# A change to a kernel

A Trainium2 kernel in raw Bass. Each change is traced through the code before it is run; then its result is given, and at the end why.

## The inputs

From the reference program:

~~~python
kernel_name = 'mk_adaln_d1_jaxref_r4_22f9aa'
~~~

The reference program's inputs, by name, type and shape:

~~~text
L0_attn_x: float32 [2, 1024, 512]
L0_attn_Wq: float32 [512, 512]
L0_attn_Wk: float32 [32, 512]
L0_attn_Wv: float32 [32, 512]
L0_attn_Wo: float32 [512, 512]
L0_attn_w_pre: float32 [512]
L0_attn_w_qn: float32 [32]
L0_attn_w_kn: float32 [32]
L0_ffn_router_weight: float32 [64, 512]
L0_ffn_e_bias: float32 [64]
L0_ffn_w_gate: float32 [64, 512, 176]
L0_ffn_w_up: float32 [64, 512, 176]
L0_ffn_w_down: float32 [64, 176, 512]
L0_ffn_sh_gate: float32 [512, 176]
L0_ffn_sh_up: float32 [512, 176]
L0_ffn_sh_down: float32 [176, 512]
L0_c: float32 [2, 512]
L0_wmod: float32 [512, 3072]
~~~

## The kernel

This version passes the check below. Parts that the changes do not touch are left out, as marked.

~~~python
import concourse.bass as bass
from concourse import mybir
from contextlib import ExitStack
B, S, D = 2, 1024, 512
H, HD = 16, 32
P = 128
NTOK = B * S
TPB = S // P
NT = NTOK // P
KC = D // P
GH = 4
NG = H // GH
# ... lines 13 to 19 stand in the diff
IA = 112
IB = EI - IA
NSH = NTOK // CAP
TPF = 2
NF = NT // TPF
RING = 3
SERIAL = 4
ROUND = 6
ROUNDS = (E - 2) // ROUND
CW = 256
CT = CW // P
CPB = S // CW
NCHUNK = NTOK // CW
QK = 3 * HD + 2
RT = 4
XT = 4
ROUTES = ((0, 4), (4, 4), (8, 4), (12, 2), (14, 2))
NR = len(ROUTES)
# ... lines 38 to 42 left out
CLOSE = NCHUNK - 1
C_ID = 0
C_COS = P
# ... lines 46 to 62 stand in the diff
            return ctx.enter_context(nc.semaphore(name))
        def sb(where, name, shape, dt=f32):
            return where.enter_context(nc.sbuf_tensor(name, shape, dt))
        xres = sb(ctx, "xres", [P, NT, D])
        con = sb(ctx, "con", [P, NCONST])
        mods = sb(ctx, "mods", [P, 3, B, D])
        mcol = sb(ctx, "mcol", [P, 2, KC, B])
        ident_b = sb(ctx, "ident_b", [P, P], bf16)
        bias_b = sb(ctx, "bias_b", [P, P], bf16)
        upper_b = sb(ctx, "upper_b", [P, P], bf16)
# ... lines 73 to 79 stand in the diff
        wo = sb(ctx, "wo", [P, KC, D])
        mv = sb(ctx, "mv", [P, NT, 2])
        ve = sb(ctx, "ve", [P, NT])
        rstd = sb(ctx, "rstd", [P, NT])
        center = sb(ctx, "center", [P, NT])
        att = ExitStack()
# ... lines 86 to 115 left out
        ex = sb(att, "ex", [P, RT, E])
# ... lines 117 to 133 left out
        sel = sb(att, "sel", [P, RT, E])
        sel_b = sb(att, "sel_b", [P, RT, E], bf16)
        selsum = sb(att, "selsum", [P, E])
        wts = sb(att, "wts", [P, RT, E])
# ... lines 138 to 144 stand in the diff
        kT = sb(att, "kT", [P, B, S], f32r)
        v_sb = sb(att, "v_sb", [P, B, TPB, HD])
# ... lines 147 to 151 left out
        rstd2 = sb(att, "rstd2", [P, 2])
        oms = sb(att, "oms", [P, CT])
        orstd = sb(att, "orstd", [P, 2, CT])
        ssq = sb(att, "ssq", [P, H + 1])
        ms = sb(att, "ms", [P, H + 1])
        rr = sb(att, "rr", [P, H + 1])
# ... lines 158 to 165 stand in the diff
        acc_a = sb(fin_a, "acc_a", [P, NF, TPF, D])
        fin_a.close()
# ... lines 168 to 193 left out
        slots = sb(moe, "slots", [P, E * HALVES], i32)
        weight = sb(moe, "weight", [P, E * HALVES])
        moe.close()
        ps = ctx.enter_context(nc.psum_tensor("ps", [P, 8, 512], f32))
        def pair(n):
            return ps[:, 2 * n:2 * n + 2, :]
        ga, sbias, cscale = (mods[:, n, :, :] for n in range(3))
        ident = con[:, C_ID:C_ID + P]
# ... lines 202 to 221 stand in the diff
        s_xg = [sem(f"s_xg{r}") for r in range(RING)]
        s_eg = [sem(f"s_eg{r}") for r in range(RING)]
        s_added = [sem(f"s_added{p}") for p in range(2)]
        s_acc_a = [sem(f"s_acc_a{c}") for c in range(NF)]
        s_acc_b = [sem(f"s_acc_b{c}") for c in range(NF)]
        s_out = sem("s_out")
        s_silu, s_first, s_firstv, s_cols, s_mod, s_modv, s_ready = (sem("s_" + n) for n in (
            "silu", "first", "firstv", "cols", "mod", "modv", "ready"))
        s_zero = sem("s_zero")
        s_rows, s_rows_out, s_gates = sem("s_rows"), sem("s_rows_out"), sem("s_gates")
        (s_var, s_rstd, s_xn, s_xT, s_hT, s_q, s_qk, s_square, s_rope, s_ms, s_rr, s_parts, s_pack, s_packT, s_mm,
         s_max, s_nmax, s_st, s_qT) = (sem("s_" + n) for n in (
             "var", "rstd", "xn", "xT", "hT", "q", "qk", "square", "rope", "ms", "rr", "parts", "pack", "packT", "mm",
             "max", "nmax", "st", "qT"))
        s_sc, s_exp, s_mask, s_pv, s_on, s_div = (sem("s_" + n) for n in ("sc", "exp", "mask", "pv", "on", "div"))
        s_rec, s_t2, s_hi2 = (sem("s_" + n) for n in ("rec", "t2", "hi2"))
# ... lines 238 to 247 stand in the diff
            "guh", "gul", "dh", "dl", "shh", "shl"))
        s_fin = sem("s_fin")
        s_yfree = sem("s_yfree")
        s_step = sem("s_step")
# ... lines 252 to 262 left out
        S_BANK, PV_BANK, Z_BANK, MAX_BANK, T_BANK = 0, 2, 3, 4, 7
        MAX_BANKS = 3
# ... lines 265 to 273 left out
        def pieces_at(i, h):
# ... lines 275 to 279 left out
            found = [(h + h // k, h, 1, 0, 512)]
# ... lines 281 to 283 left out
        def max_view(n, heads, width):
            bank = ps[:, MAX_BANK + n % MAX_BANKS, :].rearrange("p (a k) -> p a k", a=heads)
# ... lines 286 to 290 left out
        def steps_at(m, lag=0):
            found = []
# ... lines 293 to 306 left out
        def unit_bank(n):
            bank = S_BANK + n % 2 if wide_units(n) < 0 else (S_BANK, S_BANK + 1, MAX_BANK, MAX_BANK + 1)[wide_units(n) % 4]
            return ps[:, bank, :].rearrange("p (a k) -> p a k", a=2)
        MOD_AT = list(range(-H // 2, H // 2))
# ... lines 311 to 319 stand in the diff
            begin = (NT, NT + 2)[r - 2] * H + (6, -2)[r - 2]
# ... lines 321 to 328 stand in the diff
            return Z_BANK if q < CLOSE else T_BANK
        def tile_bank(t):
            return {CT * CLOSE - 1: T_BANK, CT * CLOSE + 1: MAX_BANK + 1}.get(t, Z_BANK)
        AT = {"normalise": -42, "turn_x": -38, "modulate": -37, "project_kv": -28, "project_q": -26,
# ... lines 333 to 344 left out
        def due(m, part, steps=1):
            found = [(*divmod(m - AT[part] - n, H), n) for n in range(steps)]
# ... lines 347 to 349 left out
        def tile_due(m, part, steps=1):
            found = []
            for q in range(CLOSE):
                tables = (FIRST_AT, SECOND_AT) if q < CLOSE - 1 else (CLOSE_FIRST_AT, CLOSE_SECOND_AT)
                for j, table in enumerate(tables):
                    n = m - finish(q) - table[part]
                    if 0 <= n < steps:
                        found.append((CT * q + j, n))
            return found
        def gate_bank(n, p):
            return 0 if isinstance(n, int) and n < RING else p
        block = ctx.enter_context(nc.Block())
        @block.sync
        def _(sp):
            sp.dma_start(ct_s[:, :, :], c_t).then_inc(s_ct, 16)
            wv = wmod.rearrange("(c p) n -> p c n", p=P)
# ... lines 366 to 373 left out
            for k in range(2):
                cols = slice(2 * k * D, 2 * (k + 1) * D)
                sp.dma_start(wmod_b[:, :, cols], wv[:, :, 2 * D:6 * D][:, :, cols]).then_inc(s_rows_in[k], 16)
            for c in range(TPB // XT, NT // XT):
# ... lines 378 to 384 stand in the diff
            for b in range(B):
                sp.dma_start(mods[:, :, b, :], rows_dram[b, 0:3 * D].rearrange("(n d) -> n d", d=D).unsqueeze(0)
                             .to_broadcast([P, 3, D])).then_inc(s_gates, 16)
# ... lines 388 to 393 left out
            sp.dma_start(h2_dram[NTOK:NTOK + EXTRA, :].rearrange("(t p) n -> p t n", p=P),
                         zeros[:, 0:D + E].unsqueeze(1).to_broadcast([P, EXTRA // P, D + E])).then_inc(s_init, 16)
            for p in range(2):
                sp.dma_start(acc_dram[p].rearrange("(t p) n -> p t n", p=P),
                             zeros[:, 0:D].unsqueeze(1).to_broadcast([P, (NTOK + EXTRA) // P, D])).then_inc(s_init, 16)
            def load_shared(n):
                for p in range(2):
                    sp.wait_ge(s_h2_out[p], 16 * (n + 1))
                for h in range(HALVES):
                    sp.dma_start(xg[n % RING][:, h, 0:D], h2_dram[n * CAP + h * P:n * CAP + (h + 1) * P, 0:D])\
                      .then_inc(s_xg[n % RING], 16)
# ... lines 405 to 445 left out
            sp.wait_ge(s_added[0], 16 * HALVES * adds_before(E, 0))
            for c in range(NF):
                sp.dma_start(acc_a[:, c, :, :], av[0][:, TPF * c:TPF * c + TPF, :]).then_inc(s_acc_a[c], 16)
            sp.wait_ge(s_added[1], 16 * HALVES * adds_before(E, 1))
# ... lines 450 to 452 left out
        @block.gpsimd
# ... lines 454 to 467 stand in the diff
                pool.wait_ge(s_var, k + 1)
                inv_sqrt(rstd[:, tiles], ve[:, tiles], STATS[k][1] - STATS[k][0])
                pool.drain()
                pool.tensor_tensor(center[:, tiles], center[:, tiles], rstd[:, tiles], ALU.mult).then_inc(s_rstd, 1)
# ... lines 472 to 476 left out
            def tile_rstd(t):
                slot = t % 2
                pool.wait_ge(s_var2, t + 1)
                inv_sqrt(rstd2[:, slot:slot + 1], ve2[:, slot:slot + 1], 1).then_inc(s_rstd2, 1)
            def causal(q, g, kt):
                n = step_of(q, g, kt)
                pool.wait_ge(s_exp, 2 * n + 2)
                at = first_query(q, kt)
# ... lines 485 to 487 left out
            def row_rms(q):
                pool.wait_ge(s_oms, q + 1)
                inv_sqrt(orstd[:, q % 2, :], oms[:, :], CT).then_inc(s_orstd, 1)
            for m in range(FIRST * H, END):
# ... lines 492 to 498 left out
                for tile, _ in due(m, "head_rms"):
# ... lines 500 to 528 stand in the diff
                r = (e + NSH) % RING
                pool.wait_ge(s_xd, e + NSH - RING + 1)
                for h in range(HALVES):
                    at = e * HALVES + h
                    pool.indirect_dma_start(
                        out=xg[r][:, h, :], out_offset=None, in_=h2_dram,
                        in_offset=bass.IndirectOffsetOnAxis(ap=slots[:, at:at + 1], axis=0)).then_inc(s_eg[r], 16)
            def add_rows(e):
                a = accumulator(e)
                if e >= 2:
                    pool.wait_ge(s_added[accumulator(e - 2)], 16 * HALVES * adds_before(e - 1, accumulator(e - 2)))
                pool.sem_inc(s_yfree, 1)
                if e and accumulator(e - 1) == a:
                    pool.wait_ge(s_added[a], 16 * HALVES * adds_before(e, a))
                pool.wait_ge(s_ya, e + NSH + 1)
                pool.wait_ge(s_yd, e + NSH + 1)
                for h in range(HALVES):
                    at = e * HALVES + h
                    pool.indirect_dma_start(
                        out=acc_dram[a], out_offset=bass.IndirectOffsetOnAxis(ap=slots[:, at:at + 1], axis=0),
                        in_=y[e % 2][:, h, :], in_offset=None, compute_op=ALU.add).then_inc(s_added[a], 16)
# ... lines 550 to 556 left out
        def _(act):
            act.dma_start(con[:, :], consts).then_inc(s_con, 16)
            act.dma_start(wkv[:, :, :], wkv_t).then_inc(s_wkv, 16)
            act.dma_start(mask_s[:, :], masks).then_inc(s_small, 16)
            act.dma_start(wqn_s[:, :], w_qn.unsqueeze(0).to_broadcast([P, HD])).then_inc(s_small, 16)
            act.dma_start(wkn_s[:, :], w_kn.unsqueeze(0).to_broadcast([P, HD])).then_inc(s_small, 16)
# ... lines 563 to 569 stand in the diff
                act.wait_ge(s_xT, t + 1)
# ... lines 571 to 578 left out
            def key_value_out(t):
# ... lines 580 to 584 left out
                act.activation(v_sb[:, b, i, :], ps[:, T_BANK, HD:2 * HD], ACT.Copy).then_inc(s_kve, 1)
# ... lines 586 to 622 left out
            def stack_out(t, q4):
# ... lines 624 to 629 left out
                at = t % CT * P
# ... lines 631 to 642 left out
            def copy_out(q, g):
# ... lines 644 to 652 left out
                act.activation(total, total, ACT.Exp, scale=-1.0).then_inc(s_rec, 1)
            def rows_T(t):
                if t:
                    act.wait_ge(s_lg, t)
                act.wait_ge(s_h2t, t + 1)
                act.activation(h2T[:, :, :], ps[:, tile_bank(t), :].rearrange("p (c t) -> p c t", t=P), ACT.Copy)\
                   .then_inc(s_h2T, 1)
            def logits_out(t):
# ... lines 661 to 663 left out
                act.wait_ge(s_lg, t + 1)
                act.activation(ex[:, t - ROUTES[r][0], :], ps[:, tile_bank(t), 0:E], ACT.Exp, scale=-1.0).then_inc(s_ex, 1)
            def store_rows(t):
                act.wait_ge(s_h2, t + 1)
                act.dma_start(h2_dram[t * P:(t + 1) * P, 0:D], h2[:, t % 2, :]).then_inc(s_h2_out[t % 2], 16)
            def store_weights(r):
                begin, n = ROUTES[r]
# ... lines 671 to 676 stand in the diff
                act.activation(sh_gu_hi[:, :, :].rearrange(flat), sh_gu[:, :, :].rearrange(flat), ACT.Copy).then_inc(s_shh, 1)
            def shared_down_hi():
                act.activation(sh_d_hi[0:IA, 0, :], sh_d[:, 0, :], ACT.Copy)
                act.activation(sh_d_hi[0:IB, 1, :], sh_d[0:IB, 1, :], ACT.Copy).then_inc(s_shh, 1)
            act.add_instruction(mybir.InstLoadActFuncSet(name=nc.get_next_instruction_name(), act_func_set_id=LN_EXP_SET))
            for m in range(FIRST * H, END):
# ... lines 683 to 705 left out
                for t, _ in tile_due(m, "rows"):
# ... lines 707 to 712 stand in the diff
                    shared_down_hi()
                if m == route_at(3, ROUTED - 1):
                    store_weights(3)
            def rows_hi(n, p):
                hold(act, s_gu, n + 1)
                act.wait_ge(s_T, n + 3)
                act.activation(x_hi[p][:, :, :].rearrange(flat), pair(0).rearrange(flat), ACT.Copy).then_inc(s_xa, 1)
            def gates(n, p):
# ... lines 721 to 723 left out
                act.activation(gact_b[p][:, :], ps[0:IB, 4 + gate_bank(n, p), 0:CAP], ACT.Silu).then_inc(s_act, 1)
            def hidden_hi(n, p):
                hold(act, s_dn, n + 1)
                act.wait_ge(s_hidden, n + 3)
# ... lines 728 to 743 left out
            def step(n, p):
                gates(n + 1, 1 - p)
                rows_hi(n + 2, p)
# ... lines 747 to 752 stand in the diff
            gates(0, 0)
# ... lines 754 to 758 left out
            step(0, 0)
# ... lines 760 to 765 stand in the diff
            down_hi(0, 0, 1)
            step(NSH - 1, 1)
            def weighted(e, p):
                hold(act, s_yfree, e + 1)
                hold(act, s_dn, e + NSH + 3)
                act.activation(y[p][:, 0, :], ps[:, 6, :], ACT.Copy,
                               scale=weight[:, ds(e * HALVES, 1)]).then_inc(s_ya, 1)
# ... lines 773 to 789 left out
        def _(pe):
# ... lines 791 to 875 left out
            def values(q, g, k):
# ... lines 877 to 883 left out
                for at in (0, CW):
                    for kt in (2 * k, 2 * k + 1):
                        off = first_query(q, kt)
                        for j in range(GH):
                            last = pe.matmul(ps[HD * j:HD * j + HD, PV_BANK, at + off:at + CW],
                                             v_sb[:, b, kt, :] if at == 0 else ones[:, :],
                                             probs[:, (n + kt % 2) % PROBS, j, off:CW], start=(kt == 0 and at == 0),
                                             stop=(kt == keys(q) - 1 and at == CW))
                last.then_inc(s_pv, 1)
            def gram(q):
# ... lines 894 to 899 stand in the diff
                        last = pe.matmul(ps[:, gram_bank(q), j * P:(j + 1) * P], rows_q, rows_q, start=(g == 0),
                                         stop=(g == NG - 1))
                last.then_inc(s_oss, 1)
            def out_project(t, half):
                q, j = divmod(t, CT)
                if half == 0 and j == 0:
                    pe.wait_ge(s_oms, q + 1)
                if half == 0 and t == CT * CLOSE - 1:
                    pe.wait_ge(s_qT, NT * NG)
                elif half == 0 and j and q < CLOSE:
                    pe.wait_ge(s_ex, t)
# ... lines 911 to 913 left out
                if half:
                    last.then_inc(s_at, 1)
            def turn(t):
# ... lines 917 to 922 stand in the diff
            def logits(t):
                pe.wait_ge(s_h2T, t + 1)
                for cc in range(KC):
                    last = pe.matmul(ps[:, tile_bank(t), 0:E], h2T[:, cc, :], rw[:, cc, :], start=(cc == 0), stop=(cc == KC - 1))
                last.then_inc(s_lg, 1)
            def count(r):
                pe.wait_ge(s_sel, r + 1)
                if r < 2:
                    pe.wait_ge(s_atd, RT * (r + 1) + 1)
                elif r == 2:
# ... lines 933 to 938 stand in the diff
                    dst = ps[:, COUNT_BANK[r], i * E:(i + 1) * E]
                    pe.matmul(dst, ones_b[:, :], seen_b[:, :], start=True, stop=False)
                    for before in range(i):
# ... lines 942 to 947 stand in the diff
                last = pe.matmul(ps[0:B, n, :], silu_c[:, k, :], wmod_b[:, k, n * D:(n + 1) * D], start=(k == 0),
# ... lines 949 to 953 left out
            for m in range(2):
                pe.wait_ge(s_firstv, m + 1)
                for cc in range(KC):
                    col = (m * KC + cc) * B
# ... lines 958 to 962 left out
            for m in range(FIRST * H, END):
                t, h = divmod(m, H)
                if m == H:
                    pe.wait_ge(s_late, 80)
# ... lines 967 to 988 left out
                for tile, _ in due(m, "pack_keys"):
# ... lines 990 to 995 stand in the diff
                    out_project(tile, half)
# ... lines 997 to 1003 left out
            def turn_rows(n, r, arrived, loads):
# ... lines 1005 to 1007 left out
                for cc in range(KC):
                    for h in range(HALVES):
                        col = (cc % 2) * CAP + h * P
                        last = pe.transpose(ps[:, cc // 2, col:col + P], xg[r][:, h, cc * P:(cc + 1) * P], ident)
                last.then_inc(s_T, 1)
            def up_parts(n, p):
                bank = gate_bank(n, p)
# ... lines 1015 to 1018 left out
            def products(to, k, p, w_hi, w_lo):
                dst, col, wide = to
                w, rows_t = ((w_hi, x_hi[p]), (w_lo, x_hi[p]), (w_hi, x_lo[p]))[k]
                for cc in range(KC):
                    last = pe.matmul(dst, w[:, cc, col:col + wide], rows_t[:, cc, :],
                                     start=(k == 0 and cc == 0), stop=(k == 2 and cc == KC - 1))
                return last
            def up_first(n, p, w_hi, w_lo):
                both, gate, upper = up_parts(n, p)
                pe.wait_ge(s_hidden, n + 2 if isinstance(n, int) and n < RING else n + 1)
                pe.wait_ge(s_xa, n + 1)
                for to in (both, gate):
                    for k in range(2):
                        products(to, k, p, w_hi, w_lo)
            def up_second(n, p, w_hi, w_lo):
# ... lines 1034 to 1058 left out
            def turn_shared(n):
                turn_rows(n, n % RING, s_xg, n // RING + 1)
            a, b = CT * CLOSE, CT * CLOSE + 1
# ... lines 1062 to 1070 stand in the diff
            up_second(0, 0, sh_gu_hi, sh_gu_lo)
            logits(a)
# ... lines 1073 to 1075 left out
            up_first(1, 1, sh_gu_hi, sh_gu_lo)
            logits(b)
            up_second(1, 1, sh_gu_hi, sh_gu_lo)
            up_third(1, 1, sh_gu_hi, sh_gu_lo)
            turn_shared(2)
            pe.wait_ge(s_posr, 4)
            down(0, 0, sh_d_hi, sh_d_lo)
            up(2, 0, sh_gu_hi, sh_gu_lo)
            count(4)
            turn_shared(3)
            down(1, 1, sh_d_hi, sh_d_lo)
            pe.wait_ge(s_posr, 5)
            for n in range(2, NSH - 2):
# ... lines 1089 to 1094 stand in the diff
            def expert_down(e, p):
                pe.wait_ge(s_dl, e + 1)
# ... lines 1097 to 1116 left out
        def _(dve):
# ... lines 1118 to 1127 left out
            def end_statistics(k):
                begin, end = STATS[k]
# ... lines 1130 to 1157 left out
            def modulation_row(n):
                dve.wait_ge(s_mod, n + 1)
                src, dst = ps[0:B, n, :], mod_rows[:, n, :]
# ... lines 1161 to 1176 left out
            half = HD // 2
# ... lines 1178 to 1253 left out
            def residual(t, n):
                q, j = divmod(t, CT)
                slot, xt = t % 2, xtile(t)
# ... lines 1257 to 1272 left out
            def shift(t):
                slot, b = t % 2, t // TPB
# ... lines 1275 to 1286 left out
            key, pos = marked, score
            def route(r, n):
                begin, size = ROUTES[r]
# ... lines 1290 to 1321 left out
                elif n == 9:
                    other, own = gs.unsqueeze(2).to_broadcast(grp), gs.unsqueeze(3).to_broadcast(grp)
# ... lines 1324 to 1358 left out
                elif n == 22:
                    dve.scalar_tensor_tensor(wts[:, u, :], wts[:, u, :], ROUTED_SCALE,
                                             wrec[:, u].unsqueeze(2).to_broadcast(all_e), ALU.mult, ALU.mult).then_inc(s_wts, 1)
                elif n == 23:
                    dve.wait_ge(s_pos, r + 1)
                    dve.tensor_copy(pos[:, u, :], ps[:, COUNT_BANK[r], 0:size * E].rearrange("p (t e) -> p t e", e=E)).then_inc(s_posr, 1)
# ... lines 1365 to 1372 left out
                elif n == 27:
                    dve.tensor_tensor(key[:, u, :], key[:, u, :], valid, ALU.mult)
                elif n == 28:
# ... lines 1376 to 1388 stand in the diff
                dve.tensor_scalar(wo[:, cc, :], wo[:, cc, :], wpre[:, cc:cc + 1], None, ALU.mult)
            flat = "p a n -> p (a n)"
            def lo_part(dst, whole, hi):
# ... lines 1392 to 1401 left out
            for m in range(FIRST * H, END):
# ... lines 1403 to 1432 left out
                if m == (NT + 1) * H + 3:
                    shared_down_lo()
                for r in range(NR - 1):
# ... lines 1436 to 1441 stand in the diff
            def hidden(n, p):
                dve.wait_ge(s_hh, n)
                dve.wait_ge(s_act, n + 1)
                bank = gate_bank(n, p)
                dve.tensor_tensor(hid[:, 0, :], gact_a[p][:, :], ps[0:IA, 2 + bank, CAP:2 * CAP], ALU.mult)
                dve.tensor_tensor(hid[0:IB, 1, :], gact_b[p][:, :], ps[IB:2 * IB, 4 + bank, 0:CAP], ALU.mult)\
                   .then_inc(s_hidden, 1)
            def hidden_lo(n, p):
# ... lines 1450 to 1453 left out
                dve.drain()
# ... lines 1455 to 1472 left out
            def shared_out(n, p, b):
                dve.wait_ge(s_gb, 16 * B)
                dve.wait_ge(s_dn, n + 3)
                for h, done in enumerate((s_ya, s_yd)):
                    dve.tensor_tensor(y[p][:, h, :], ps[:, 6 + h, :], b, ALU.mult).then_inc(done, 1)
                dve.drain()
                for h in range(HALVES):
                    xt = xtile(n * HALVES + h)
                    dve.tensor_tensor(xt, xt, y[p][:, h, :], ALU.add)
                dve.drain()
# ... lines 1483 to 1500 stand in the diff
            for n in range(10):
                route(4, n)
            step(0, 0)
            for n in range(10, ROUTED):
                route(4, n)
# ... lines 1506 to 1512 stand in the diff
            shared_out(NSH - 2, 0, gb[:, B - 1, :])
# ... lines 1514 to 1517 left out
            def weighted(e, p):
                dve.wait_ge(s_yfree, e + 1)
                dve.wait_ge(s_dn, e + NSH + 3)
                dve.tensor_scalar(y[p][:, 1, :], ps[:, 7, :], weight[:, ds(e * HALVES + 1, 1)], None,
                                  ALU.mult).then_inc(s_yd, 1)
# ... lines 1523 to 1528 left out
            def add_gated(c, arrived, acc):
                dve.wait_ge(arrived[c], 16)
                part = acc[:, c, :, :]
# ... lines 1532 to 1548 left out
            dve.drain()
            for c in range(NF):
                add_gated(c, s_acc_b, acc_b).then_inc(s_fin, 1)
def shape_constants(np):
    p = np.arange(P)
    con = np.zeros((P, NCONST), np.float32)
    con[:, C_ID:C_ID + P] = np.eye(P)
    masks = np.zeros((P, 2 * P), np.float32)
    masks[:, 0:P] = np.where(p[None, :] <= p[:, None], 0.0, -1e30)
    masks[:, P:2 * P] = p[:, None] < p[None, :]
    inv = np.float32(1.0) / np.float32(10000.0) ** (np.arange(0, HD, 2, dtype=np.float32) / np.float32(HD))
    ang = np.arange(S, dtype=np.float32)[:, None] * inv[None, :]
    c, s = np.cos(ang), np.sin(ang)
    tile = lambda a: a.reshape(TPB, P, HD).transpose(1, 0, 2).reshape(P, TPB * HD)
    con[:, C_COS:C_SIN] = tile(np.concatenate([c, c], 1))
# ... lines 1564 to 1581 stand in the diff
        "x": np.ascontiguousarray(a["L0_attn_x"].reshape(NTOK, D)),
        "c_t": chunks(np.ascontiguousarray(a["L0_c"].T)),
        "wmod": np.ascontiguousarray(a["L0_wmod"]),
# ... lines 1585 to 1592 left out
        "gate_up": np.ascontiguousarray(gate_up.reshape(E, KC, P, 2 * EI).transpose(0, 2, 1, 3)),
        "w_down": np.ascontiguousarray(a["L0_ffn_w_down"]),
        "sh_gate_up": chunks(join(a["L0_ffn_sh_gate"], a["L0_ffn_sh_up"])),
# ... lines 1596 to 1602 stand in the diff
    args = [nc.dram_tensor(f"in_{n}", v.shape, mybir.dt.from_np(v.dtype), kind="ExternalInput").ap()
# ... lines 1604 to 1608 left out
~~~

## The check

Each version is built for the chip and then run in the instruction-level simulator with its race detector on. The run must end, and the outputs must be finite and agree with the reference within bounds. A version can fail by a data race, a semaphore race, a deadlock, NaN or inf, wrong values, a read of memory that it has not written, or a refusal by the build. The simulator fills memory that was never written with NaN and refuses most reads of bytes that still belong to an earlier tile.

## Change 1, to the kernel above

~~~diff
--- before.py
+++ after.py
@@ -13,7 +13,7 @@
 E, EI, TOPK, GROUPS, TOPG = 64, 176, 8, 8, 4
 CAP = 2 * 1024 * TOPK // E
 HALVES = CAP // P
-NSLOT = E * CAP
+ROUND_P = 1.5 * 2 ** 23 * P
 ROUTED_SCALE = 2.5
 LN_EPS, RMS_EPS = 1e-5, 1e-6
 EXTRA = CAP
@@ -46,17 +46,17 @@
 C_SIN = C_COS + TPB * HD
 C_EROW = C_SIN + TPB * HD
 C_TRI = C_EROW + E
-C_TRASH = C_TRI + GROUPS * GROUPS
-NCONST = C_TRASH + 2 * RT * TOPK
+C_IOTA = C_TRI + GROUPS * GROUPS
+NCONST = C_IOTA + P
 def build_program(nc, x, c_t, wmod, wq_t, wkv_t, wo_t, w_pre, w_qn, w_kn, router_t, e_bias,
-                  gate_up, w_down, sh_gate_up, sh_down, consts, masks, tokids, slot_init, out):
-    f32, f32r, bf16, i32 = mybir.dt.float32, mybir.dt.float32r, mybir.dt.bfloat16, mybir.dt.int32
+                  gate_up, w_down, sh_gate_up, sh_down, consts, masks, tokens, slot_init, out):
+    f32, f32r, i32 = mybir.dt.float32, mybir.dt.float32r, mybir.dt.int32
+    bf16, f16 = mybir.dt.bfloat16, mybir.dt.float16
     ALU, ACT, AX = mybir.AluOpType, mybir.ActivationFunctionType, mybir.AxisListType
     ds = bass.ds
     h2_dram = nc.dram_tensor("h2_dram", [NTOK + EXTRA, D + E], f32).ap()
     acc_dram = [nc.dram_tensor(f"acc_dram{p}", [NTOK + EXTRA, D], f32).ap() for p in range(2)]
     rows_dram = nc.dram_tensor("rows_dram", [B, 4 * D], f32).ap()
-    slot_dram = nc.dram_tensor("slot_dram", [NSLOT + 2 * RT * TOPK * P, 1], i32).ap()
     ctx = ExitStack()
     with ctx:
         def sem(name):
@@ -73,7 +73,7 @@
         ones_b = sb(ctx, "ones_b", [P, P], bf16)
         ones = sb(ctx, "ones", [P, HD])
         mhalf = sb(ctx, "mhalf", [P, NT + 1])
-        tokid = sb(ctx, "tokid", [P, NT], i32)
+        token = sb(ctx, "token", [P, NT])
         ebias = sb(ctx, "ebias", [P, E])
         wkq = sb(ctx, "wkq", [P, HD])
         rw = sb(ctx, "rw", [P, KC, E])
@@ -138,7 +138,8 @@
         wsum = sb(att, "wsum", [P, RT])
         wrec = sb(att, "wrec", [P, RT])
         key8 = sb(att, "key8", [P, RT, TOPK])
-        miss8 = sb(att, "miss8", [P, RT, TOPK])
+        row8 = sb(att, "row8", [P, RT, TOPK])
+        col8 = sb(att, "col8", [P, RT, TOPK])
         h2 = sb(att, "h2", [P, 2, D])
         h2T = sb(att, "h2T", [P, KC, P])
         sq = sb(att, "sq", [P, H + 1, HD])
@@ -158,8 +159,10 @@
         nmax = sb(att, "nmax", [P, 2, H])
         seen = sb(att, "seen", [P, E])
         seen_b = sb(att, "seen_b", [P, E], bf16)
-        idx8 = sb(att, "idx8", [P, 2, RT, TOPK], i32)
-        pay = sb(att, "pay", [P, 2, RT], i32)
+        hot_row = sb(att, "hot_row", [P, TOPK, P], f16)
+        hot_col = sb(att, "hot_col", [P, TOPK, E * HALVES], f16)
+        found = sb(att, "found", [P, E * HALVES])
+        spare = sb(att, "spare", [P, E * HALVES])
         att.close()
         moe = ExitStack()
         fin_a = ExitStack()
@@ -202,20 +205,18 @@
         cos = con[:, C_COS:C_SIN].rearrange("p (t d) -> p t d", d=HD)
         sin = con[:, C_SIN:C_EROW].rearrange("p (t d) -> p t d", d=HD)
         erow = con[:, C_EROW:C_TRI]
-        tri = con[:, C_TRI:C_TRASH].rearrange("p (a b) -> p a b", b=GROUPS)
-        trash = con[:, C_TRASH:NCONST].rearrange("p (r t j) -> p r t j", r=2, j=TOPK)
+        tri = con[:, C_TRI:C_IOTA].rearrange("p (a b) -> p a b", b=GROUPS)
+        iota = con[:, C_IOTA:NCONST]
         s_ct = sem("s_ct")
         s_mod_in = [sem(f"s_mod_in{m}") for m in range(2)]
         s_rows_in = [sem(f"s_rows_in{k}") for k in range(2)]
         s_con, s_small = sem("s_con"), sem("s_small")
         s_x = [sem(f"s_x{c}") for c in range(NT // XT)]
-        s_slot_init = sem("s_slot_init")
+        s_spare = sem("s_spare")
         s_init = sem("s_init")
         s_wq, s_wkv, s_late = sem("s_wq"), sem("s_wkv"), sem("s_late")
         s_h2_out = [sem(f"s_h2_out{p}") for p in range(2)]
         s_wts, s_wts_out = sem("s_wts"), sem("s_wts_out")
-        s_slot = [sem(f"s_slot{p}") for p in range(2)]
-        s_slots_in = sem("s_slots_in")
         s_sh_w = sem("s_sh_w")
         s_wu = [sem(f"s_wu{p}") for p in range(2)]
         s_wd = [sem(f"s_wd{p}") for p in range(2)]
@@ -238,10 +239,12 @@
         s_kv, s_kve, s_exr, s_posr = (sem("s_" + n) for n in ("kv", "kve", "exr", "posr"))
         s_gb = sem("s_gb")
         s_pack_k, s_qp = sem("s_pack_k"), sem("s_qp")
-        (s_oss, s_oms, s_orstd, s_at, s_atd, s_var2, s_rstd2, s_h2, s_h2t, s_h2T, s_lg, s_ex, s_sel, s_pos,
-         s_pay) = (sem("s_" + n) for n in (
-             "oss", "oms", "orstd", "at", "atd", "var2", "rstd2", "h2", "h2t", "h2T", "lg", "ex", "sel", "pos",
-             "pay"))
+        (s_oss, s_oms, s_orstd, s_at, s_atd, s_var2, s_rstd2, s_h2, s_h2t, s_h2T, s_lg, s_ex, s_sel,
+         s_pos) = (sem("s_" + n) for n in (
+             "oss", "oms", "orstd", "at", "atd", "var2", "rstd2", "h2", "h2t", "h2T", "lg", "ex", "sel",
+             "pos"))
+        s_hot_row, s_hot_col, s_hot, s_place, s_found, s_slots = (sem("s_" + n) for n in (
+            "hot_row", "hot_col", "hot", "place", "found", "slots"))
         s_T, s_xa, s_xd, s_gu, s_act, s_hidden, s_hh, s_hid, s_dn, s_ya, s_yd = (sem("s_e" + n) for n in (
             "T", "xa", "xd", "gu", "act", "hidden", "hh", "hid", "dn", "ya", "yd"))
         s_guh, s_gul, s_dh, s_dl, s_shh, s_shl = (sem("s_" + n) for n in (
@@ -311,9 +314,7 @@
         STATS = ((0, XT), (XT, TPB), (TPB, NT))
         def route_of(t):
             return next(r for r, (begin, n) in enumerate(ROUTES) if begin <= t < begin + n)
-        def slotted(r):
-            return sum(16 * ROUTES[k][1] * TOPK for k in range(r % 2, r + 1, 2))
-        COUNTED, ROUTED = 23, 31
+        COUNTED, ROUTED = 23, 33
         def route_at(r, n):
             if r < 2:
                 return (RT * r + 8) * H + 6 + n // 2 + (1 if n >= COUNTED else 0)
@@ -321,8 +322,15 @@
             return begin + n // 4 if n < COUNTED else begin + 7 + (n - COUNTED) // 4
         COUNT_AT = (NT // 2 + 1) * H + 1, (NT // 2 + 5) * H + 1, route_at(2, 0) + 6, route_at(3, 0) + 6
         COUNT_BANK = Z_BANK, Z_BANK, MAX_BANK + 2, MAX_BANK + 2, Z_BANK
-        def fill_at(r, k):
-            return (RT * r + 9) * H + 8 + k if r < 2 else route_at(2, ROUTED - 1) + 1 + k * 3 // 4
+        ODD, EVEN = (24, 29, 33, 39), (16, 19, 23, 26)
+        ODD_PLACE, EVEN_PLACE = (28, 31, 38, 41), (18, 21, 25, 28)
+        def hot_at(t):
+            return (RT * (t // RT) + 8) * H + (ODD if t < 2 * RT else EVEN)[t % RT]
+        def place_at(t):
+            return (RT * (t // RT) + 8) * H + (ODD_PLACE if t < 2 * RT else EVEN_PLACE)[t % RT]
+        def place_bank(t):
+            bank, col = (Z_BANK, 0) if t < 2 * RT else (MAX_BANK + 2, 0) if t < 3 * RT else (MAX_BANK + t % 4 // 2, CAP + t % 2 * P)
+            return ps[:, bank, col:col + P]
         def finish(q):
             return (CT * q + 4) * H
         def gram_bank(q):
@@ -378,7 +386,7 @@
                 load_x(c)
             sp.dma_start(wo[:, :, :], wo_t).then_inc(s_late, 16)
             sp.dma_start(rw[:, :, :], router_t).then_inc(s_late, 16)
-            sp.dma_start(slot_dram[0:NSLOT, :].rearrange("(p s) c -> p (s c)", p=P), slot_init).then_inc(s_slot_init, 16)
+            sp.dma_start(spare[:, :], slot_init).then_inc(s_spare, 16)
             sp.wait_ge(s_rows, 1)
             sp.dma_start(rows_dram, mod_rows[:, :, :].rearrange("b n d -> b (n d)")).then_inc(s_rows_out, 16)
             sp.wait_ge(s_rows_out, 16)
@@ -454,14 +462,6 @@
         def _(pool):
             def inv_sqrt(dst, src, n):
                 return pool.tensor_tensor(dst, src, mhalf[:, 0:n], ALU.pow)
-            def fill_slots(r, k):
-                if k == 0:
-                    pool.wait_ge(s_pay, r + 1)
-                    pool.wait_ge(s_slot_init, 16)
-                ii, j = divmod(k, TOPK)
-                pool.indirect_dma_start(
-                    out=slot_dram, out_offset=bass.IndirectOffsetOnAxis(ap=idx8[:, r % 2, ii, j:j + 1], axis=0),
-                    in_=pay[:, r % 2, ii:ii + 1], in_offset=None).then_inc(s_slot[r % 2], 16)
             pool.memset(h2[:, :, :], 0.0).then_inc(s_zero, 1)
             def tiles_rstd(k):
                 tiles = slice(*STATS[k])
@@ -500,29 +500,12 @@
                     head_rms(tile)
                 if m == H + 13:
                     tiles_rstd(2)
-                for r in range(3):
-                    for k in range(RT * TOPK):
-                        if m == fill_at(r, k):
-                            fill_slots(r, k)
-            fills = iter(range(ROUTES[3][1] * TOPK))
-            for k in range(3):
-                fill_slots(3, next(fills))
             row_rms(CLOSE)
             for t in (CT * CLOSE, CT * CLOSE + 1):
-                for k in range(3):
-                    fill_slots(3, next(fills))
                 tile_rstd(t)
-            for k in fills:
-                fill_slots(3, k)
-            for k in range(ROUTES[4][1] * TOPK):
-                fill_slots(4, k)
-            for r in (NR - 2, NR - 1):
-                pool.wait_ge(s_slot[r % 2], slotted(r))
             for p in range(2):
                 pool.wait_ge(s_h2_out[p], 16 * (NT // 2))
-            pool.dma_start(slots[:, :], slot_dram[0:NSLOT, :].rearrange("(p s) c -> p (s c)", p=P))\
-                .then_inc(s_slots_in, 16)
-            pool.wait_ge(s_slots_in, 16)
+            pool.wait_ge(s_slots, 1)
             pool.wait_ge(s_wts_out, 16 * NR)
             pool.wait_ge(s_init, 48)
             def gather(e):
@@ -563,7 +546,7 @@
             act.wait_ge(s_ct, 16)
             act.activation(silu_c[:, :, :], ct_s[:, :, :], ACT.Silu).then_inc(s_silu, 1)
             act.dma_start(wpre[:, :], w_pre).then_inc(s_late, 16)
-            act.dma_start(tokid[:, :], tokids).then_inc(s_late, 16)
+            act.dma_start(token[:, :], tokens).then_inc(s_late, 16)
             act.dma_start(ebias[:, :], e_bias.unsqueeze(0).to_broadcast([P, E])).then_inc(s_late, 16)
             def modulate(t):
                 b = t // TPB
@@ -671,6 +654,10 @@
                 act.wait_ge(s_wts, r + 1)
                 act.dma_start(h2_dram[begin * P:(begin + n) * P, D:D + E].rearrange("(t p) e -> p t e", p=P),
                               wts[:, 0:n, :]).then_inc(s_wts_out, 16)
+            def weigh(t, half):
+                act.wait_ge(s_hot_row, 2 * t + half + 1)
+                part = hot_row[:, 4 * half:4 * half + 4, :]
+                act.activation(part, part, ACT.Copy, scale=token[:, t:t + 1]).then_inc(s_hot, 1)
             flat = "p a n -> p (a n)"
             def shared_up_hi():
                 act.wait_ge(s_sh_w, 48)
@@ -707,6 +694,10 @@
                     rows_T(t)
                 for t, _ in tile_due(m, "out"):
                     logits_out(t)
+                for t in range(3 * RT):
+                    for half in range(2):
+                        if m == hot_at(t) + half:
+                            weigh(t, half)
                 if m == (NT + 1) * H:
                     shared_up_hi()
                 if m == (NT + 1) * H + 2:
@@ -747,6 +738,9 @@
                 hidden_hi(n + 1, 1 - p)
             a, b = CT * CLOSE, CT * CLOSE + 1
             rows_hi(0, 0)
+            for t in (12, 13):
+                for half in range(2):
+                    weigh(t, half)
             store_rows(a)
             rows_T(a)
             logits_out(a)
@@ -760,6 +754,9 @@
             store_weights(4)
             for n in range(1, NSH - 2):
                 step(n, n % 2)
+                if n <= 2:
+                    for half in range(2):
+                        weigh(13 + n, half)
             up_hi(0, 0, 1)
             step(NSH - 2, 0)
             up_hi(1, 1, 1)
@@ -894,6 +891,8 @@
                 pe.wait_ge(s_div, (q + 1) * NG)
                 if q:
                     pe.wait_ge(s_ex, CT * q)
+                if q in (3, 5):
+                    pe.wait_ge(s_found, q - 1)
                 for j in range(CT):
                     for g in range(NG):
                         rows_q = oT[:, q % 2, g, j * P:(j + 1) * P]
@@ -917,6 +916,8 @@
                 pe.wait_ge(s_h2, t + 1)
                 if t in (RT, 2 * RT):
                     pe.wait_ge(s_posr, t // RT)
+                if t in (RT + 1, 2 * RT + 1):
+                    pe.wait_ge(s_found, t // RT * 2 - 1)
                 for cc in range(KC):
                     last = pe.transpose(ps[:, tile_bank(t), cc * P:(cc + 1) * P], h2[:, t % 2, cc * P:(cc + 1) * P], ident)
                 last.then_inc(s_h2t, 1)
@@ -933,6 +934,7 @@
                     pe.wait_ge(s_qT, NT * NG)
                 elif r == 3:
                     pe.wait_ge(s_posr, r)
+                    pe.wait_ge(s_found, 3 * RT // 2)
                 else:
                     pe.wait_ge(s_ex, NT)
                 for i in range(ROUTES[r][1]):
@@ -942,6 +944,23 @@
                         pe.matmul(dst, ones_b[:, :], sel_b[:, before, :], start=False, stop=False)
                     last = pe.matmul(dst, upper_b[:, :], sel_b[:, i, :], start=False, stop=True)
                 last.then_inc(s_pos, 1)
+            def place(t):
+                pe.wait_ge(s_hot, 2 * t + 2)
+                pe.wait_ge(s_hot_col, 2 * t + 2)
+                if t < 2 * RT and t % RT == 0:
+                    pe.wait_ge(s_atd, t + RT + 2)
+                elif t < 2 * RT and t % RT == 2:
+                    pe.wait_ge(s_ex, t + RT)
+                    pe.wait_ge(s_found, t // 2)
+                elif t == 2 * RT:
+                    pe.wait_ge(s_posr, 3)
+                elif t == 2 * RT + 2:
+                    pe.wait_ge(s_found, t // 2)
+                own = t >= 3 * RT
+                for j in range(TOPK):
+                    last = pe.matmul(place_bank(t), hot_row[:, j, :], hot_col[:, j, :], start=(j == 0 and (own or t % 2 == 0)),
+                                     stop=(j == TOPK - 1 and (own or t % 2 == 1)))
+                last.then_inc(s_place, 1)
             def modulation_row(n, k):
                 if k == 0:
                     pe.wait_ge(s_rows_in[n // 2], 16)
@@ -990,6 +1009,9 @@
                     pack_keys(tile)
                 if m in COUNT_AT:
                     count(COUNT_AT.index(m))
+                for tile in range(3 * RT):
+                    if m == place_at(tile):
+                        place(tile)
                 for q in chunk_due(m, "gram"):
                     gram(q)
                 for tile, half in tile_due(m, "project", 2):
@@ -1062,9 +1084,11 @@
             turn_shared(0)
             pe.wait_ge(s_ex, a)
             gram(CLOSE)
+            place(12)
             for t in (a, b):
                 for half in range(2):
                     out_project(t, half)
+            place(13)
             pe.wait_ge(s_shl, 1)
             up_first(0, 0, sh_gu_hi, sh_gu_lo)
             turn(a)
@@ -1089,6 +1113,8 @@
                 up(n + 1, 1 - n % 2, sh_gu_hi, sh_gu_lo)
                 turn_shared(n + 2)
                 down(n, n % 2, sh_d_hi, sh_d_lo)
+                if n <= 3:
+                    place(12 + n)
             def expert_up(e, p):
                 pe.wait_ge(s_gul, e + 1)
                 up(e + NSH, p, e_gu_hi[p], e_gu_lo[p])
@@ -1376,13 +1402,41 @@
                     for ii in range(size):
                         dve.max(key8[:, ii, :], key[:, ii, :])
                 elif n == 29:
-                    if r >= 2:
-                        dve.wait_ge(s_slot[r % 2], slotted(r - 2))
-                    dve.tensor_copy(pay[:, r % 2, u], tokid[:, begin:begin + size])
-                    dve.scalar_tensor_tensor(miss8[:, u, :], key8[:, u, :], 0.0, trash[:, r % 2, u, :], ALU.is_equal, ALU.mult)
+                    dve.tensor_scalar(row8[:, u, :], key8[:, u, :], P - 1 - (P - 1) / 2, ROUND_P, ALU.add, ALU.add)
+                elif n == 30:
+                    dve.tensor_scalar(row8[:, u, :], row8[:, u, :], -ROUND_P, None, ALU.add)
+                elif n == 31:
+                    dve.scalar_tensor_tensor(col8[:, u, :], key8[:, u, :], P - 1.0, row8[:, u, :], ALU.add, ALU.subtract)
                 else:
-                    dve.scalar_tensor_tensor(idx8[:, r % 2, u, :], key8[:, u, :], -1.0, miss8[:, u, :], ALU.add, ALU.add)\
-                       .then_inc(s_pay, 1)
+                    dve.tensor_scalar(row8[:, u, :], row8[:, u, :], 1.0 / P, -1.0, ALU.mult, ALU.add)
+            def hot(t, half):
+                begin = ROUTES[route_of(t)][0]
+                js = slice(4 * half, 4 * half + 4)
+                steps = iota.unsqueeze(1).to_broadcast([P, 4, P])
+                if half == 0:
+                    dve.drain()
+                    if t:
+                        dve.wait_ge(s_place, t)
+                for dst, src, done in ((hot_row, row8, s_hot_row), (hot_col, col8, s_hot_col)):
+                    dve.tensor_tensor(dst[:, js, :], steps, src[:, t - begin, js].unsqueeze(2).to_broadcast([P, 4, P]),
+                                      ALU.is_equal).then_inc(done, 1)
+            def collect(k):
+                dve.wait_ge(s_place, 2 * k + 2)
+                if k == 0:
+                    last = dve.tensor_copy(found[:, :], place_bank(2 * k))
+                else:
+                    dve.drain()
+                    last = dve.tensor_tensor(found[:, :], found[:, :], place_bank(2 * k), ALU.add)
+                if 2 * k >= 3 * RT:
+                    dve.drain()
+                    last = dve.tensor_tensor(found[:, :], found[:, :], place_bank(2 * k + 1), ALU.add)
+                last.then_inc(s_found, 1)
+            def finish_slots():
+                dve.wait_ge(s_spare, 16)
+                dve.drain()
+                dve.scalar_tensor_tensor(spare[:, :], found[:, :], 0.0, spare[:, :], ALU.is_equal, ALU.mult)
+                dve.drain()
+                dve.scalar_tensor_tensor(slots[:, :], found[:, :], -1.0, spare[:, :], ALU.add, ALU.add).then_inc(s_slots, 1)
             def scale_out(cc):
                 if cc == 0:
                     dve.wait_ge(s_late, 80)
@@ -1436,6 +1490,12 @@
                     for n in range(ROUTED):
                         if m == route_at(r, n):
                             route(r, n)
+                for tile in range(3 * RT):
+                    if tile % 2 == 0 and m == place_at(tile + 1) + 1:
+                        collect(tile // 2)
+                    for part in range(2):
+                        if m == hot_at(tile) + part:
+                            hot(tile, part)
             def rows_lo(n, p):
                 dve.wait_ge(s_xa, n + 1)
                 lo_part(x_lo[p], pair(0), x_hi[p]).then_inc(s_xd, 1)
@@ -1483,18 +1543,23 @@
             a, b = CT * CLOSE, CT * CLOSE + 1
             divide(CLOSE, NG - 1)
             rows_lo(0, 0)
+            hot(12, 0)
+            hot(12, 1)
             mean_square(CLOSE)
             dve.drain()
             for p in range(2):
                 dve.memset(hid_lo[p][IB:2 * IB, 1, :].bitcast(f32), 0.0)
             dve.drain()
             dve.sem_inc(s_hidden, 2)
+            hot(13, 0)
+            hot(13, 1)
             residual(a, 0)
             residual(a, 1)
             residual(b, 0)
             shift(a)
             residual(b, 1)
             shift(b)
+            collect(6)
             hidden(0, 0)
             rows_lo(1, 1)
             hidden_lo(0, 0)
@@ -1506,7 +1571,16 @@
             shared_out(0, 0, gb[:, 0, :])
             for n in range(1, NSH - 2):
                 step(n, n % 2)
+                if n == 1:
+                    hot(14, 0)
+                    hot(14, 1)
                 shared_out(n, n % 2, gb[:, n // (NSH // B), :])
+                if n == 2:
+                    hot(15, 0)
+                    hot(15, 1)
+                elif n == 3:
+                    collect(7)
+                    finish_slots()
             dve.wait_ge(s_wts_out, 16 * NR)
             up_lo(0, 0)
             step(NSH - 2, 0, 0, NSH % RING)
@@ -1564,18 +1638,18 @@
     con[:, C_SIN:C_EROW] = tile(np.concatenate([-s, s], 1))
     con[:, C_EROW:C_TRI] = 2 * np.arange(E) + 1
     g = np.arange(GROUPS)
-    con[:, C_TRI:C_TRASH] = (g[None, :] < g[:, None]).reshape(1, -1)
-    con[:, C_TRASH:NCONST] = NSLOT + 1 + np.arange(2 * RT * TOPK)[None, :] * P + p[:, None]
-    tokid = (np.arange(NT)[None, :] * P + p[:, None]).astype(np.int32)
-    slot = (NTOK + (np.arange(E * HALVES) % HALVES)[None, :] * P + p[:, None]).astype(np.int32)
-    return con, masks, tokid, slot
+    con[:, C_TRI:C_IOTA] = (g[None, :] < g[:, None]).reshape(1, -1)
+    con[:, C_IOTA:NCONST] = p[None, :]
+    token = (np.arange(NT)[None, :] * P + p[:, None] + 1).astype(np.float32)
+    slot = (NTOK + 1 + (np.arange(E * HALVES) % HALVES)[None, :] * P + p[:, None]).astype(np.float32)
+    return con, masks, token, slot
 def kernel(**inputs):
     import numpy as np
     import concourse.bacc as bacc
     from concourse.bass_utils import run_bass_kernel_spmd
     a = {k: np.asarray(v) for k, v in inputs.items()}
     chunks = lambda w: np.ascontiguousarray(w.reshape(KC, P, -1).transpose(1, 0, 2))
-    con, masks, tokid, slot = shape_constants(np)
+    con, masks, token, slot = shape_constants(np)
     join = lambda g, u: np.concatenate([g, u[..., IA:], u[..., :IA]], axis=-1)
     gate_up = join(a["L0_ffn_w_gate"], a["L0_ffn_w_up"])
     arrays = {
@@ -1596,7 +1670,7 @@
         "sh_down": np.ascontiguousarray(a["L0_ffn_sh_down"]),
         "consts": con,
         "masks": masks,
-        "tokids": tokid,
+        "tokens": token,
         "slot_init": slot,
     }
     nc = bacc.Bacc("TRN2", target_bir_lowering=False, num_devices=1)
~~~

### Trace

1. Hunks, in order.
- Constants: `NSLOT` goes, `ROUND_P` comes; `C_IOTA` (128 columns) replaces `C_TRASH`; `slot_dram` goes; `f16` is added.
- SBUF: `token` f32; `row8`, `col8`; `hot_row`, `hot_col` f16 [128, 8, 128]; `found`, `spare`, all in `att`.
- Semaphores: `s_slot`, `s_slots_in`, `s_pay`, `s_slot_init` go; `s_spare`, `s_hot_row`, `s_hot_col`, `s_hot`, `s_place`, `s_found`, `s_slots` come.
- `ROUTED` 31 to 33; `hot_at`, `place_at`, `place_bank` (banks 3, 6, then 4 and 5 at column 256 or 384).
- SP loads `spare`. Pool loses `fill_slots` and the `slots` DMA, and waits on `s_slots`.
- ACT gains `weigh`. PE gains `place` and `s_found` waits in `gram`, `turn`, `count`.
- DVE: route steps 29 to 32, `hot`, `collect`, `finish_slots`, which writes `slots`.
- Host: `token` and `slot` become float32, plus 1.

2. Operands. Matmul f16 by f16, K=128, M=128, N=128, fp32 out: legal shape. `token` = 128t + p + 1 runs up to 2048, and f16 holds every integer to 2048 exactly. `collect` has one PSUM input. The two SBUF inputs of `hot` both start at partition 0. `hot_row` and `hot_col` take 2 KiB each per partition, and the total cannot be formed. Nothing here is refused by a printed rule.

3. Arithmetic. `erow` = 2e+1; the lines forming `key` are left out. The old index was key−1 = p·128+s into `slots[p, s]`. The DVE computes in fp32, so `row8` after n=30 is key+63.5 rounded to a multiple of 128, `col8` = key+127−row8, row = row8/128−1.
- With s = 2e+h and p the position mod 128, key = 128p+s+1.
- key=1 (p=0, s=0): 64.5 rounds to 128, col 0, row 0.
- key=128 (s=127): 191.5 rounds to 128, col 127, row 0.
- key=129: 192.5 rounds to 256, col 0, row 1.
- key=0 (dropped): 63.5 rounds to 0, row −1, which matches no `iota` value.
`finish_slots` gives found−1 where filled, and (NTOK+1+…)−1 where empty: the old values.

4. Schedule against routing, H=16. Route 0 ends at 128+6+16+1 = 151; `hot_at(0)` = 152. Route 1 writes `row8` at n=29, m = 192+6+14+1 = 213; `hot_at(3)+1` = 168 precedes it. `hot_at(4)` = 216 follows 215. Route 2: begin = 256+6 = 262, n=32 at 262+7+2 = 271; `hot_at(8)` = 272. Route 3: begin = 288−2 = 286, n=29 at 294; `hot(11, 1)` is at 283. Each `hot` reads its own route's `row8`, behind `dve.drain()`.

5. Handshake on `hot_row`. `hot(t, 0)` waits `s_place >= t`, so place(t−1) has read both buffers. `weigh` waits `2*t + half + 1`; `place` waits `2*t + 2` on `s_hot` and `s_hot_col`. Placements for tiles 0 to 3 are at 156, 159, 166, 169, and the hots at 152, 157, 161, 167 each follow the previous placement. No cycle appears in these slots.

6. Bank 3 for tiles 0 to 7: can another user clear the bits between place(0) (start, m=156) and place(1) (m=159)? place(0) waits `s_atd >= 6`, so tile 5's projection has been read. `turn(5)` waits `s_found >= 1`, and `collect(0)` is at m=160. place(2) waits `s_ex >= 6` and `s_found >= 1`. `gram(3)` waits `s_found >= 2`, from `collect(1)` at 170. The second round mirrors this: `s_atd >= 10`, `turn(9)` on `s_found >= 3`, `gram(5)` on 4. The tables `FIRST_AT`, `SECOND_AT` are left out; the added waits cover each handover printed.

7. Bank 6 for tiles 8 to 11. place(8) waits `s_posr >= 3`, the copy of count 2. place(10) waits `s_found >= 5`. `count(3)` at 292 waits `s_found >= 6`, given by `collect(5)` at 285. Closed by those three lines.

8. Tiles 12 to 15. `MAX_BANK + t % 4 // 2` puts 12, 13 in bank 4 (columns 256, 384) and 14, 15 in bank 5. Each is its own group with `start` at j=0. The Trainium skill, "PSUM — Partial Sum Buffer", states that a start clears the bits of the whole bank but keeps the data, and that two engines in one bank and quadrant collide whatever their columns. So place(13) leaves tile 12's sums readable.
- Does `up_first(0, 0)` write bank 4 while `collect(6)` reads? `up_first` sits after place(13); `collect(6)` waits `s_place >= 14` only. `gates` and `hidden` read `4 + gate_bank`, columns 0:256, partitions 0 to 127 together, so the up products write bank 4 for n=0.
- `up_first` handles `both, gate`; `upper` comes later. `up_parts` is left out, so whether `gate` is a bank 4 part is not printed.
- `up_first(0)` waits `s_hidden >= 2`, given by `dve.sem_inc(s_hidden, 2)` before `hot(13)`, and `s_xa >= 1`. Neither follows `collect(6)`.

9. Following the order further. `collect(6)` comes after `shift(b)`. On PE, `up_second(0, 0)` comes after `turn(a)`, which waits `s_h2 >= 15`; its increment is unseen, and from `shift(a)` or the residual it precedes `collect(6)`. No PE wait on `s_found >= 7` is printed. In the other direction, `collect(6)` has no wait on `s_gu` of its own. `residual(b, ·)` orders it after `out_project(b)` only, which precedes place(13). `gates(0)` on ACT reads bank 4 after `s_gu`, also unordered with `collect(6)`. With IA=112, `hidden` reads `ps[0:IA, 2+bank, CAP:2*CAP]` and bank 4 partitions 0:128 for the IB parts, so some product for n=0 certainly writes bank 4 with no edge to `collect(6)`. The bytes are disjoint (0:256 against 256:512); the bank is shared.

10. The same pattern for 14, 15. In the PE loop, n=2: `up(3, 1)` writes bank 5, then place(14) writes bank 5 columns 256:384. `gates(3, 1)` on ACT reads bank 5 after `s_gu`. place(14) waits `s_hot >= 30`, from `weigh(14)` after `step(1)`, which holds `gates(2)`; `gates(3)` is in `step(2)`, later. `down(2)` has left-out waits, plausibly on the hidden values of step 2 only. So place(14) against `gates(3)` and `hidden(3)` in bank 5 shows no ordering. `gate_bank(2)` = 0, `gate_bank(3, 1)` = 1.

11. Aliasing. `slots` (in `moe`) is now written by DVE, after `collect(7)`; `found`, `spare`, `hot_*` live in `att`, which `moe` overlays. The allocation lines are left out, so the overlap with `xg`, `x_hi`, `y` cannot be formed. The old `idx8`, `pay` sat at the same place in `att` and were 288 bytes against about 5 KiB now. The removed `s_slot` waits guarded only removed buffers.

12. Weighing. Arithmetic, counts and the handshakes of steps 4 to 7 close. Steps 9 and 10 leave cross-engine accesses to banks 4 and 5 with no printed ordering, in disjoint columns, and these stand on every schedule. The check counts a bank conflict as a data race. The overlay of step 11 is a second, only possible, fault. The forecast is a data race, first at `collect(6)` against the bank 4 products.

Verdict before the run: it fails with a data race (chance of passing: 42 in 100).

### Result

The version failed with a data race.

~~~text
PsumBankConflict: PSUM bank conflict (core 0): DVE READ(ps) and the earlier PE WRITE(ps) both use PSUM bank 4, partitions 0-31, and nothing orders them: the earlier instruction is PE instruction #3151 and engine DVE is only synchronized with PE instructions through #3127.
Prior Instruction I-7937 :  PE Matmult out=[dt.float32@ps_set+2048:[[4096, 128], [1, 256]]] in=[dt.float32r@x_lo0_set+768:[[1024, 128], [1, 256]], dt.float32r@sh_gu_hi_set+1168:[[1408, 128], [1, 128]]] start_tensor_calc=False stop_tensor_calc=True tile_size=(128, 128) tile_position=(0, 0) 
Current Instruction I-11263 : DVE TensorTensor out=[dt.float32@found_set:[[128, 128], [1, 128]]] in=[dt.float32@found_set:[[128, 128], [1, 128]], dt.float32@ps_set+2304:[[4096, 128], [1, 128]]] op=AluOpType.add 
~~~

## Trying a fix

Step 9 found it: the DVE read at ps+2304 is `collect(6)` on bank 4; PE #3151 writes ps+2048 from x_lo0, tile 0's up product. A wait on `s_found` must separate them. Step 10's bank 5 slip gets the same cure, with `place(14)` moved to bank 4.

~~~diff
--- before.py
+++ after.py
@@ -330,5 +330,5 @@
             return (RT * (t // RT) + 8) * H + (ODD_PLACE if t < 2 * RT else EVEN_PLACE)[t % RT]
         def place_bank(t):
-            bank, col = (Z_BANK, 0) if t < 2 * RT else (MAX_BANK + 2, 0) if t < 3 * RT else (MAX_BANK + t % 4 // 2, CAP + t % 2 * P)
+            bank, col = (Z_BANK, 0) if t < 2 * RT else (MAX_BANK + 2, 0) if t < 3 * RT else (MAX_BANK + t // (NT - 1), CAP + t % 2 * P)
             return ps[:, bank, col:col + P]
         def finish(q):
@@ -1090,4 +1090,5 @@
                     out_project(t, half)
             place(13)
+            pe.wait_ge(s_found, 7)
             pe.wait_ge(s_shl, 1)
             up_first(0, 0, sh_gu_hi, sh_gu_lo)
@@ -1111,4 +1112,6 @@
             pe.wait_ge(s_posr, 5)
             for n in range(2, NSH - 2):
+                if n in (3, 4):
+                    pe.wait_ge(s_found, n + 5)
                 up(n + 1, 1 - n % 2, sh_gu_hi, sh_gu_lo)
                 turn_shared(n + 2)
@@ -1432,4 +1435,8 @@
                     last = dve.tensor_tensor(found[:, :], found[:, :], place_bank(2 * k + 1), ALU.add)
                 last.then_inc(s_found, 1)
+            def collect_own(t):
+                dve.wait_ge(s_place, t + 1)
+                dve.drain()
+                dve.tensor_tensor(found[:, :], found[:, :], place_bank(t), ALU.add).then_inc(s_found, 1)
             def finish_slots():
                 dve.wait_ge(s_spare, 16)
@@ -1554,4 +1561,5 @@
             hot(13, 0)
             hot(13, 1)
+            collect(6)
             residual(a, 0)
             residual(a, 1)
@@ -1560,5 +1568,4 @@
             residual(b, 1)
             shift(b)
-            collect(6)
             hidden(0, 0)
             rows_lo(1, 1)
@@ -1577,8 +1584,9 @@
                 shared_out(n, n % 2, gb[:, n // (NSH // B), :])
                 if n == 2:
+                    collect_own(14)
                     hot(15, 0)
                     hot(15, 1)
                 elif n == 3:
-                    collect(7)
+                    collect_own(15)
                     finish_slots()
             dve.wait_ge(s_wts_out, 16 * NR)
~~~

`collect(6)` raises `s_found` to 7 before `up_first(0, 0)`. `down(2)` and `down(3)` likely wait for the hidden values, so banks 4 and 5 are free for `place(14)` and `place(15)`; counts 8 and 9 hold back `up(4)` and `up(5)`. The moved `collect(6)` needs only placements before it. Deadlock through a left-out wait is a small risk; the overlay of `hot_row` and `slots` with the expert buffers, perhaps hidden so far, is the larger. Chance of passing: 73 in 100.

The patched version passed the check.

The pass confirms that the patched version orders banks 4 and 5 for the simulator (it was not run on a chip). It cures the fault. It gives up overlap: `up_first(0, 0)`, `up(4)` and `up(5)` await `collect` reads, and `residual(a, 0)` follows `collect(6)`. "tile 0's up product" is false: those weight columns, 112:240, hold gate and up parts of block 0. That `down(2)` frees bank 4 and `down(3)` frees bank 5 was a guess from waits that are left out; step 10's hunks ran with the rest, unproven alone.

## Why change 1 failed

The rule, from the Trainium skill, "PSUM — Partial Sum Buffer": two engines must not use one bank and quadrant unordered, even in disjoint columns. Before the change the printed readers of these products were `gates` (through `s_gu`, line left out) and `hidden` (behind `s_act`). The change adds a DVE reader of bank 4, `collect(6)`, which waits only for `s_place >= 14`. The products issued after `place(13)` write the same bank, and nothing orders them with that read. A chip would be harmed whenever the two overlap in time: that page reports status 1004 and mostly wrong read data (not run here).

The trace in hindsight. Step 9 decided it, inferring the bank 4 writes from what `gates` and `hidden` read. Steps 8 and 9 hold where they decide. Two details are wrong and change nothing: step 1's "all in `att`" does not hold for `token`, which is in `ctx`, and in step 9 `hidden` reads only partitions 64:128 of bank 4 (`ps[IB:2*IB, 4 + bank, 0:CAP]`), while `gates` reads 0:64.

The message shows that the products for n=0 write bank 4: the named write is the last product, k=2, after `up_first`. It does not settle whether `gate`, in step 8, is a bank 4 part. Steps 6, 8 and 9 rested on left-out lines (`FIRST_AT`, `up_parts`, the `s_h2` increment); step 10 guessed the waits of `down(2)`.

The bank 5 race that step 10 suspects was never reported by a run: the first run stopped at bank 4, and the patched version changed both places together. Step 11's overlay stands in the patched version, where `hot_row`, `found` and `slots` keep their allocations, and it raised nothing in the simulator.

To carry over. When a change parks a new matmul result in the free columns of a PSUM bank that other matmuls still write, list the other accesses to that bank by a different engine, both against the new matmul and against the new reader, and find an order for each pair. Reads of other results by ACT and DVE count as well as PE writes. Disjoint columns order nothing; the unit is bank and quadrant.
